# A change to a kernel

A Trainium2 kernel in raw Bass. Each change is traced through the code before it is run; then its result is given, and at the end why.

## The inputs

From the reference program:

~~~python
kernel_name = 'mk_conv_preact_d1_conv_nchw512_05ad7e'
_drawn_inputs = setup_inputs
def setup_inputs(seed: int = 0):
    np.random.seed(seed)
    _w = jnp.asarray
    def _rec_inputs():
        import jax
        import jax.numpy as jnp
        _gk = jax.random.key(seed)
        x = -8.268e-05 + 0.9999 * jax.random.normal(jax.random.fold_in(_gk, 1), (32, 512, 56, 56), jnp.float32)
        return x
    x = _rec_inputs()
    def _L0_conv_setup():
        import jax, jax.numpy as jnp
        import numpy as np
        IN_C = 512
        OUT_C = 512
        S = 1
        EPS = 1e-05
        key = jax.random.key(seed)
        k1, k2 = jax.random.split(key)
        x = jax.random.normal(k1, (32, IN_C, 56, 56), dtype=jnp.float32)
        conv = jax.random.normal(k2, (IN_C + (OUT_C - 1) * S, 1, 1), dtype=jnp.float32)
        gamma = jnp.ones((OUT_C,), dtype=jnp.float32)
        beta = jnp.zeros((OUT_C,), dtype=jnp.float32)
        return {'x': x, 'conv': conv, 'gamma': gamma, 'beta': beta}
    _L0_conv_all = _L0_conv_setup()
    _L0_conv_in = {k: v for k, v in _L0_conv_all.items() if k in ('conv', 'gamma', 'beta', )}
    del _L0_conv_all
    return {
        "x": x,
        "L0_conv_conv": _L0_conv_in["conv"],
        "L0_conv_gamma": _L0_conv_in["gamma"],
        "L0_conv_beta": _L0_conv_in["beta"],
    }
def setup_inputs(seed=0):
    import zlib
    import numpy as np
    out = dict(_drawn_inputs(seed))
    spreads = {'L0_conv_gamma': (1.0, 0.2), 'L0_conv_beta': (0.0, 0.1)}
    factors = {}
    for name, (base, spread) in spreads.items():
        noise = np.random.default_rng([zlib.crc32(name.encode()), seed]).standard_normal(out[name].shape)
        drawn = base * np.exp(spread * noise) if base else spread * noise
        out[name] = jnp.asarray(drawn.astype(out[name].dtype))
    for name, factor in factors.items():
        out[name] = (out[name] * factor).astype(out[name].dtype)
    return out
~~~

## The kernel

This version passes the check below. Parts that the changes do not touch are left out, as marked.

~~~python
from contextlib import ExitStack
import numpy as np
import concourse.bass as bass
from concourse import mybir
F32 = mybir.dt.float32
F16 = mybir.dt.float16
ALU = mybir.AluOpType
ACT = mybir.ActivationFunctionType
AX_X = mybir.AxisListType.X
P = 128
GROUPS = 32
GN_EPS = 1e-5
BN_EPS = 1e-5
G_SCALE = 64.0
W_MAX = 1024.0
SPILLED = (3, 6, 9, 12)
THREE = (1, 2, 3, 5, 6, 7, 9, 10, 11, 12)
LO_DVE = 2
THREE2 = (1, 4, 8, 11)
STORE_LAG = 4
def conv_block_kernel(nc, x, conv, gamma, beta, group_avg, out):
    B, C, S = x.shape
    CT = C // P
    NCH = 7
    N = S // NCH
    PAIRS = B // 2
    U = 2 * NCH
    WCOLS = (2 * CT - 1) * P
    DCOLS = (CT - 1) * P
    NBANK = 7
    TAPS = conv.shape[0]
    NSP = len(SPILLED)
    FORMED = [l for l in range(U) if l not in SPILLED]
    NF = len(FORMED)
    assert NF % 2 == 0 and FORMED[:2] == [0, 1]
    NT, NT2 = len(THREE), len(THREE2)
    CH = CT // 2
    YS = 2
    YT = NSP // YS
    SPLITS = 3
    assert NSP % YS == 0 and NT % 2 == 0 and set(SPILLED) <= set(THREE)
    def blocks_of(chunks, three):
        blocks = []
        for l in chunks:
            if l in three:
                blocks += [(l, "both", 0), (l, "both", 1), (l, "low", 0), (l, "high", 0), (l, "low", 1),
                           (l, "high", 1)]
            else:
                blocks += [(l, "whole", ot) for ot in range(CT)]
        first = [[b[0] for b in blocks].index(l) for l in chunks] + [len(blocks)]
        return blocks, first
    BLOCKS, FIRST = blocks_of(range(U), THREE)
    NB = len(BLOCKS)
    short = -NB % NBANK
    rounds = (NB + short) // NBANK
    BANK = [b for i in range(rounds)
            for b in range(NBANK - ((i + 1) * short // rounds - i * short // rounds))]
    assert len(BANK) == NB
    BLOCKS2, FIRST2 = blocks_of(FORMED, THREE2)
    NB2 = len(BLOCKS2)
    assert NB2 % (NBANK + 1) == 0 and set(THREE2) <= set(FORMED)
    SUMS = [(0, "low", 0), (2, "high", 0), (1, "low", 1), (3, "high", 1)]
    RESULTS = []
# ... lines 64 to 69 left out
    PLACE = {l: q + (U if offset else 0) for q, (l, offset) in enumerate(RESULTS)}
    RELEASE = [PLACE[FORMED[r - 2]] + 1 - 2 - (U if r < 2 else 0) for r in range(NF)]
# ... lines 72 to 74 left out
    y_scratch = nc.dram_tensor("y_scratch", (PAIRS, NSP, P, CT * N), F32, kind="Internal").ap()
# ... lines 76 to 78 left out
    with ExitStack() as ctx:
        def sb(name, shape, dt=F32):
            return ctx.enter_context(nc.sbuf_tensor(name, shape, dt))
        def sem(name):
            return ctx.enter_context(nc.semaphore(name))
        xbuf = sb("xbuf", [P, 2, CT, S])
        split = sb("split", [P, SPLITS, 2, CT + CH, N], F16)
        y_sb = sb("y_sb", [P, YS, CT, N])
        work = sb("work", [P, 5 * CT * N])
        hankel = work[:, 0:WCOLS]
        diffs = work[:, WCOLS:WCOLS + 2 * DCOLS].rearrange("p (a u) -> p a u", a=2)
        taps = work[:, WCOLS + 2 * DCOLS:WCOLS + 2 * DCOLS + TAPS]
        chunks = work[:, :].rearrange("p (i t n) -> p i t n", i=5, t=CT)
        y_tmp = chunks[:, 0]
        both_sb = chunks[:, 1].rearrange("p (a t) n -> p a t n", a=2)
        x_sum = chunks[:, 2].rearrange("p (a t) n -> p a t n", a=2)
        g2 = chunks[:, 0:2]
        r2 = chunks[:, 2:4]
        x_sum2 = chunks[:, 4].rearrange("p (a t) n -> p a t n", a=2)
        w_hi = sb("w_hi", [P, WCOLS], F16)
# ... lines 99 to 117 left out
        y_stats = sb("y_stats", [P, CT, NCH, 6])
# ... lines 119 to 130 left out
        banks = [ctx.enter_context(nc.psum_tensor(f"y_ps{i}", [P, 512], F32)) for i in range(NBANK)]
        stat_ps = ctx.enter_context(nc.psum_tensor("stat_ps", [P, 512], F32))
# ... lines 133 to 144 left out
        g_ready = sem("g_ready")
        hi_ready = sem("hi_ready")
        lo_ready = sem("lo_ready")
        lo1_ready = sem("lo1_ready")
        x_sum_ready = sem("x_sum_ready")
        sum_hi_ready = sem("sum_hi_ready")
        sum_lo_ready = sem("sum_lo_ready")
        y_done = sem("y_done")
        both_moved = sem("both_moved")
        y_summed = sem("y_summed")
        y_counted = sem("y_counted")
        y_out = [sem(f"y_out_{i}") for i in range(YS)]
        dve_link = sem("dve_link")
# ... lines 158 to 172 left out
        sum_ready = sem("sum_ready")
        out_done = [sem(f"out_done_{i}") for i in range(U)]
        block = ctx.enter_context(nc.Block())
        def cols(k):
            return slice(k * N, (k + 1) * N)
        @block.sync
        def _(sp):
            def at(view, i, base):
                return view[base] if type(i) is int else view[base:][i]
            def chunk(view, i, base, l):
                return at(view, i, base)[l // NCH][:, :, cols(l % NCH)]
            def load_x(i, base, l):
                h, k = l // NCH, l % NCH
                sp.dma_start(xbuf[:, h, :, cols(k)], chunk(x_v, i, base, l)).then_inc(x_in[h][k], 16)
            def store_y(i, base, l):
                spill = SPILLED.index(l)
                slot = spill % YS
                sp.wait_ge(y_summed, CT * (NT * (i + base) + THREE.index(l) + 1))
                sp.dma_start(at(y_v, i, base)[spill], y_sb[:, slot]).then_inc(y_out[slot], 16)
            for l in range(2):
                load_x(0, 0, l)
            sp.dma_start(taps, conv_rows).then_inc(conv_in, 16)
            sp.dma_start(hankel, hankel_src).then_inc(conv_in, 16)
            sp.dma_start(gavg[:, :], group_avg).then_inc(const_in, 16)
            with nc.allow_non_contiguous_dma(reason="two vectors of 512 values"):
                sp.dma_start(gam[:, :], gamma.rearrange("(t p) -> p t", p=P)).then_inc(const_in, 16)
                sp.dma_start(bet[:, :], beta.rearrange("(t p) -> p t", p=P)).then_inc(const_in, 16)
            for l in range(2, U):
                load_x(0, 0, l)
            def pair(i, base, first=False, last=False):
                for l in range(U):
                    lagged = (l - 2) % U
                    if lagged in SPILLED and not (first and l < 2):
                        store_y(i, base + (l - 2) // U, lagged)
                    sp.wait_ge(lo_ready, U * (i + base) + l + 1)
                    sp.wait_ge(lo1_ready, U * (i + base) + l + 1)
                    load_x(i, 0 if last else base + 1, l)
# ... lines 210 to 213 left out
            for l in range(U - 2, U):
                if l in SPILLED:
                    store_y(0, PAIRS - 1, l)
            def load_y(i, base, spill):
                sp.dma_start(y_sb[:, spill % YS], at(y_v, i, base)[spill]).then_inc(y_back[spill % YS], 16)
            for slot in range(YS):
                sp.wait_ge(y_out[slot], 16 * YT * PAIRS)
                sp.wait_ge(y_counted, CT * (U * (PAIRS - 1) + SPILLED[NSP - YS + slot] + 1))
                load_y(0, 0, slot)
            def store_out(i, base, q):
                l, offset = RESULTS[q]
                sp.wait_ge(sum_ready, U * (i + base) - 2 + q + 1)
                sp.dma_start(chunk(out_v, i, base + offset, l),
                             xbuf[:, l // NCH, :, cols(l % NCH)]).then_inc(out_done[l], 16)
            def reload_x(i, base, l):
                sp.wait_ge(out_done[l], 16 * (i + base))
                load_x(i, base, l)
            def pair2(i, base, first=False, last=False):
                for q in range(U):
                    if first and q < 2:
                        continue
                    store_out(i, base, q)
                    if RESULTS[q][0] in SPILLED:
                        spill = SPILLED.index(RESULTS[q][0]) + YS
                        if spill < NSP:
                            load_y(i, base, spill)
                        elif not last:
                            load_y(i, base + 1, spill - NSP)
                    if q >= STORE_LAG and not (first and q < STORE_LAG + 2):
                        l, offset = RESULTS[q - STORE_LAG]
                        if not (last and offset == 0):
                            reload_x(i, base + offset + 1, l)
                    if q < STORE_LAG and not first:
                        l, offset = RESULTS[q - STORE_LAG + U]
                        reload_x(i, base + offset, l)
# ... lines 249 to 257 left out
        def _(dve):
            v = nc.vector
            links = [0, 0]
            def link(ins):
                links[1] += 1
                ins.then_inc(dve_link, 1)
                dve.wait_ge(dve_link, links[0] + links[1])
# ... lines 265 to 270 left out
            def pass_wait(source):
                v.tensor_copy(fence[:, :], source)
# ... lines 273 to 277 left out
            def second_moments(image):
                dve.wait_ge(gm_ready, image + 1)
                link(v.tensor_copy(g_mean[:, :], stat_ps[:, 0:CT]))
                link(v.tensor_tensor(dev[:, :], x_mv[:, :, 0], g_mean[:, :], ALU.subtract))
                link(v.tensor_tensor(dev2[:, :], dev[:, :], dev[:, :], ALU.mult))
                v.tensor_tensor(g_e[:, :], x_mv[:, :, 1], dev2[:, :], ALU.add).then_inc(ge_ready, 1)
            def variance(image):
                dve.wait_ge(gv_ready, image + 1)
                v.tensor_scalar(g_var[:, :], stat_ps[:, CT:2 * CT], GN_EPS, None, ALU.add).then_inc(var_ready, 1)
# ... lines 287 to 291 left out
            def coefficients(image, h):
                dve.wait_ge(std_ready, image + 1)
                newton(g_r[:, :], g_t[:, :], g_var[:, :], g_std[:, :])
                link(v.scalar_tensor_tensor(coef[:, h, 0, :], g_r[:, :], G_SCALE, g_t[:, :], ALU.mult, ALU.mult))
                link(v.scalar_tensor_tensor(coef[:, h, 1, :], g_mean[:, :], -1.0, coef[:, h, 0, :],
                                            ALU.mult, ALU.mult))
                v.tensor_copy(coef_all[:, image], coef[:, h]).then_inc(coef_ready, 1)
            def make_lo(h, k, place, n):
                dve.wait_ge(hi_ready, n + 1)
                v.tensor_tensor(split[:, place, 1, 0:LO_DVE], xbuf[:, h, 0:LO_DVE, cols(k)],
                                split[:, place, 0, 0:LO_DVE],
                                ALU.subtract).then_inc(lo_ready, 1)
            def sum_y(j, l, first):
                t = THREE.index(l)
                y = y_sb[:, SPILLED.index(l) % YS] if l in SPILLED else y_tmp
                if l in SPILLED and not (first and SPILLED.index(l) < YS):
                    spill = SPILLED.index(l)
                    dve.wait_ge(y_out[spill % YS], 16 * (YT * j + spill // YS))
                if l not in SPILLED and not (first and l == 0):
                    dve.wait_ge(y_counted, CT * (U * j + l))
                for ot, kind, row in SUMS:
                    dve.wait_ge(both_moved, CH * (NT * j + t) + row + 1)
                    block = BLOCKS.index((l, kind, row))
                    dve.wait_ge(y_done, NB * j + block + 1)
                    v.tensor_tensor(y[:, ot, :], banks[BANK[block]][:, 0:N], both_sb[:, t % 2, row, :],
                                    ALU.add).then_inc(y_summed, 1)
            def count_y(j, l):
                if l in THREE:
                    y = y_sb[:, SPILLED.index(l) % YS] if l in SPILLED else y_tmp
                    for place, (ot, _, _) in enumerate(SUMS):
                        dve.wait_ge(y_summed, CT * (NT * j + THREE.index(l)) + place + 1)
                        v.bn_stats(y_stats[:, ot, l % NCH, :], y[:, ot, :]).then_inc(y_counted, 1)
                else:
                    for ot in range(CT):
                        block = FIRST[l] + ot
                        dve.wait_ge(y_done, NB * j + block + 1)
                        v.bn_stats(y_stats[:, ot, l % NCH, :],
                                   banks[BANK[block]][:, 0:N]).then_inc(y_counted, 1)
            def image_moments(image, n):
                dve.wait_ge(y_counted, CT * (n + 1))
                pass_wait(y_stats[:, 0, NCH - 1, 0:1])
                for ot in range(CT):
                    last = v.bn_aggr(y_mv1[:, ot, :], y_stats[:, ot, :, :].rearrange("p k s -> p (k s)"))
                link(last)
                return v.tensor_copy(y_mv[:, :, image, :], y_mv1[:, :, :])
            def set_up_kernel():
                dve.wait_ge(conv_in, 32)
                link(v.tensor_reduce(w_scale[:, 0:1], taps, AX_X, ALU.max, apply_absolute_value=True))
                link(v.tensor_scalar(w_scale[:, 0:1], w_scale[:, 0:1], 1e-15, 1.0 / W_MAX, ALU.max, ALU.mult))
# ... lines 341 to 361 left out
            coefficients(0, 0)
            links[0], links[1] = links[0] + links[1], 0
            prologue_links = links[0] - 1
            AHEAD = 11
            LAST = (NCH - 1 - AHEAD) % NCH
            PER_IMAGE = 1 + 3 + 4 + 2 + 1
            def pair(j, first=False, last=False):
                for l in range(U):
                    h, k = l // NCH, l % NCH
                    n = U * j + l
                    image = 2 * j + h
                    if k == 0:
                        links[0], links[1] = prologue_links + PER_IMAGE * image, int(first and h == 0)
                    counted = range(l + AHEAD, l + AHEAD + 1)
                    if first and l <= LAST:
                        left = U - NCH
                        counted = range(NCH + left * l // (LAST + 1), NCH + left * (l + 1) // (LAST + 1))
                    if first and l <= LAST:
                        make_lo(h, k, l % SPLITS, n)
                    for c in counted:
                        if not (last and c >= U):
                            stats = count_x(j + c // U, c % U)
                            if c % NCH == NCH - 1:
                                link(stats)
                                channel_moments(c % U // NCH)
                    ahead = not (last and h == 1)
                    behind = (l - 2) % U
                    if ahead and k == LAST + 3:
                        variance(image + 1)
                    if behind in THREE and not (first and l < 2):
                        sum_y(j + (l - 2) // U, behind, first and l >= 2)
                    if not (first and l <= LAST):
                        make_lo(h, k, l % SPLITS, n)
                    if not (first and l < 2):
                        count_y(j + (l - 2) // U, behind)
                    if ahead and k == LAST + 1:
                        second_moments(image + 1)
                    if ahead and k == LAST + 3:
                        coefficients(image + 1, 1 - h)
                        assert links[1] == PER_IMAGE
                    if k == 1 and not (first and h == 0):
                        image_moments(image - 1, n - 2)
            pair(0, first=True)
            with dve.Fori(1, PAIRS - 1) as j:
                pair(j)
            pair(PAIRS - 1, last=True)
            for l in range(U - 2, U):
                if l in THREE:
                    sum_y(PAIRS - 1, l, False)
                count_y(PAIRS - 1, l)
            links[0], links[1] = prologue_links + PER_IMAGE * (B - 1) + 1, 0
            link(image_moments(B - 1, U * PAIRS - 1))
            for ot in range(CT):
# ... lines 415 to 419 left out
            link(v.scalar_tensor_tensor(b_var[:, :], v_sum[:, :], 1.0 / B, m_mv[:, :, 1], ALU.mult, ALU.add))
            v.tensor_scalar(b_var[:, :], b_var[:, :], w_scale[:, 2:3], None, ALU.add).then_inc(bvar_ready, 1)
            def batch_coefficients():
                dve.wait_ge(bstd_ready, 1)
# ... lines 424 to 462 left out
            def pair2(j, first=False):
                for l in range(U):
                    done, offset = RESULTS[l]
                    if l in SPILLED:
                        add_spilled(j, l)
                        continue
                    r = FORMED.index(l)
                    if not (first and r < 2):
                        add_formed(j + offset, done)
                    make_lo2(NF * j + r, r % 2)
                    if first and r == 0:
                        batch_coefficients()
# ... lines 475 to 479 left out
        @block.gpsimd
        def _(pool):
            p = nc.gpsimd
            def pair(j, first=False):
                for l in range(U):
                    h, k, n = l // NCH, l % NCH, U * j + l
                    if l in THREE:
                        t = THREE.index(l)
                        pool.wait_ge(g_ready, n + 1)
                        if not (first and t < 2):
                            pool.wait_ge(sum_hi_ready, NT * j + t - 1)
                        p.tensor_tensor(x_sum[:, t % 2], xbuf[:, h, 0:CH, cols(k)], xbuf[:, h, CH:, cols(k)],
                                        ALU.add).then_inc(x_sum_ready, 1)
                        pool.wait_ge(sum_hi_ready, NT * j + t + 1)
                        p.tensor_tensor(split[:, l % SPLITS, 1, CT:], x_sum[:, t % 2],
                                        split[:, l % SPLITS, 0, CT:], ALU.subtract).then_inc(sum_lo_ready, 1)
                    pool.wait_ge(hi_ready, n + 1)
                    p.tensor_tensor(split[:, l % SPLITS, 1, LO_DVE:CT], xbuf[:, h, LO_DVE:, cols(k)],
                                    split[:, l % SPLITS, 0, LO_DVE:CT], ALU.subtract).then_inc(lo1_ready, 1)
            pool.wait_ge(w_ready, 1)
            pair(0, first=True)
            with pool.Fori(1, PAIRS) as j:
                pair(j)
            def pair2(j, first=False):
                for l in THREE2:
                    r, t = FORMED.index(l), THREE2.index(l)
                    pool.wait_ge(g2_ready, NF * j + r + 1)
                    if not (first and t < 2):
                        pool.wait_ge(sum_hi2_ready, NT2 * j + t - 1)
                    p.tensor_tensor(x_sum2[:, t % 2], g2[:, r % 2, 0:CH], g2[:, r % 2, CH:],
                                    ALU.add).then_inc(x_sum2_ready, 1)
                    pool.wait_ge(sum_hi2_ready, NT2 * j + t + 1)
                    p.tensor_tensor(split[:, r % 2, 1, CT:], x_sum2[:, t % 2], split[:, r % 2, 0, CT:],
                                    ALU.subtract).then_inc(sum_lo2_ready, 1)
            pair2(0, first=True)
            with pool.Fori(1, PAIRS) as j:
                pair2(j)
        @block.scalar
        def _(act):
            a = nc.scalar
            def std(image):
                act.wait_ge(var_ready, image + 1)
                a.activation(g_std[:, :], g_var[:, :], ACT.Sqrt).then_inc(std_ready, 1)
            def normalise(j, l):
                h, k = l // NCH, l % NCH
                if k == 0:
                    act.wait_ge(coef_ready, 2 * j + h + 1)
                for ct in range(CT):
                    last = a.activation(xbuf[:, h, ct, cols(k)], xbuf[:, h, ct, cols(k)], ACT.Identity,
                                        bias=coef[:, h, 1, ct:ct + 1], scale=coef[:, h, 0, ct:ct + 1])
                last.then_inc(g_ready, 1)
            def make_hi(j, l, first):
                h, k, n = l // NCH, l % NCH, U * j + l
                if l in THREE:
                    act.wait_ge(x_sum_ready, NT * j + THREE.index(l) + 1)
                if l >= SPLITS:
                    act.wait_ge(y_done, NB * j + FIRST[l - SPLITS + 1])
                elif not first:
                    before = max(c for c in range(U) if c % SPLITS == l)
                    act.wait_ge(y_done, NB * (j - 1) + FIRST[before + 1])
                if l in THREE:
                    a.copy(split[:, l % SPLITS, 0, CT:], x_sum[:, THREE.index(l) % 2]).then_inc(sum_hi_ready, 1)
                act.wait_ge(g_ready, n + 1)
                a.copy(split[:, l % SPLITS, 0, 0:CT], xbuf[:, h, :, cols(k)]).then_inc(hi_ready, 1)
            def move_both(j, l, reused):
                t = THREE.index(l)
                if reused:
                    act.wait_ge(y_summed, CT * (NT * j + t - 1))
                for row in range(CH):
                    block = BLOCKS.index((l, "both", row))
                    act.wait_ge(y_done, NB * j + block + 1)
                    a.copy(both_sb[:, t % 2, row, :], banks[BANK[block]][:, 0:N]).then_inc(both_moved, 1)
            std(0)
            normalise(0, 0)
            def pair(j, first=False, last=False):
                for l in range(U):
                    if (l - 2) % U in THREE and not (first and l < 2):
                        move_both(j + (l - 2) // U, (l - 2) % U, not (first and THREE.index((l - 2) % U) < 2))
                    make_hi(j, l, first)
                    ahead = not (last and l >= NCH)
                    if l % NCH == 5 and ahead:
                        std(2 * j + l // NCH + 1)
                    if not (last and l == U - 1):
                        normalise(j + (l + 1) // U, (l + 1) % U)
            pair(0, first=True)
            with act.Fori(1, PAIRS - 1) as j:
                pair(j)
            pair(PAIRS - 1, last=True)
            for l in range(U - 2, U):
                if l in THREE:
                    move_both(PAIRS - 1, l, True)
            def fetch_coefficients(image, h):
                a.copy(coef[:, h], coef_all[:, image]).then_inc(coef2_ready, 1)
            def normalise2(j, l):
                h, k, r = l // NCH, l % NCH, FORMED.index(l)
                act.wait_ge(x_in[h][k], 16 * (PAIRS + j + 1))
                for ct in range(CT):
                    last = a.activation(g2[:, r % 2, ct, :], xbuf[:, h, ct, cols(k)], ACT.Identity,
                                        bias=coef[:, h, 1, ct:ct + 1], scale=coef[:, h, 0, ct:ct + 1])
                last.then_inc(g2_ready, 1)
# ... lines 580 to 596 left out
                    tiles, func = [(ot, BLOCKS2.index((l, "both", row))) for ot, _, row in SUMS], ACT.Identity
                else:
                    tiles, func = [(ot, BLOCKS2.index((l, "whole", ot))) for ot in range(CT)], ACT.Relu
# ... lines 600 to 603 left out
            def pair2(j, first=False):
                for l in FORMED:
                    h, r = l // NCH, FORMED.index(l)
                    if r == 0 or FORMED[r - 1] // NCH != h:
                        fetch_coefficients(2 * j + h, h)
                        act.wait_ge(coef2_ready, 2 * j + h + 1)
                    n = NF * j + r
                    if not (first and r < 2):
                        act.wait_ge(lo2_ready, n - 1)
                    normalise2(j, l)
                    if first and r == 2:
                        act.wait_ge(bn_ready, 1)
                    if not (first and r < 2):
                        done, offset = RESULTS[l]
                        relu(j + offset, done, first and r < 4)
                    make_hi2(j, l, first)
                    if first and r == 0:
                        act.wait_ge(bvar_ready, 1)
                        a.activation(b_std[:, :], b_var[:, :], ACT.Sqrt).then_inc(bstd_ready, 1)
            act.wait_ge(y_done, NB * PAIRS)
            act.wait_ge(y_counted, CT * U * PAIRS)
            pair2(0, first=True)
            with act.Fori(1, PAIRS) as j:
                pair2(j)
# ... lines 628 to 630 left out
        def _(pe):
            t = nc.tensor
            def group_means(image):
                pe.wait_ge(mv_ready, image + 1)
                t.matmul(stat_ps[:, 0:CT], gavg[:, :], x_mv[:, :, 0], start=True, stop=True).then_inc(gm_ready, 1)
            def group_variances(image):
                pe.wait_ge(ge_ready, image + 1)
                t.matmul(stat_ps[:, CT:2 * CT], gavg[:, :], g_e[:, :], start=True, stop=True).then_inc(gv_ready, 1)
            def form(ps, place, ot):
                for ct in range(CT):
                    tile = slice((ct + ot) * P, (ct + ot + 1) * P)
                    hi, lo = split[:, place, 0, ct, :], split[:, place, 1, ct, :]
                    t.matmul(ps, w_hi[:, tile], hi, start=(ct == 0), stop=False)
                    t.matmul(ps, w_hi[:, tile], lo, start=False, stop=False)
                    last = t.matmul(ps, w_lo[:, tile], hi, start=False, stop=(ct == CT - 1))
                return last
            def form_half(ps, place, kind, row):
                if kind == "both":
                    base, w = CT, [(w[:, CH * P:]) for w in (w_hi, w_lo)]
                else:
                    side = int(kind == "high")
                    base, w = side * CH, [w[:, side] for w in (d_hi, d_lo)]
                for c in range(CH):
                    tile = slice((c + row) * P, (c + row + 1) * P)
                    hi, lo = split[:, place, 0, base + c, :], split[:, place, 1, base + c, :]
                    t.matmul(ps, w[0][:, tile], hi, start=(c == 0), stop=False)
                    t.matmul(ps, w[0][:, tile], lo, start=False, stop=False)
                    last = t.matmul(ps, w[1][:, tile], hi, start=False, stop=(c == CH - 1))
                return last
            def products(j, l, first, next_image):
                pe.wait_ge(lo_ready, U * j + l + 1)
                pe.wait_ge(lo1_ready, U * j + l + 1)
                if l in THREE:
                    pe.wait_ge(sum_lo_ready, NT * j + THREE.index(l) + 1)
                for block in range(FIRST[l], FIRST[l + 1]):
                    if block == FIRST[l] + 2 and next_image is not None:
                        group_variances(next_image)
                    earlier = [b for b in range(block) if BANK[b] == BANK[block]]
                    before = [b for b in range(NB) if BANK[b] == BANK[block]]
                    if earlier:
                        bank_free(j, earlier[-1])
                    elif not first:
                        bank_free(j - 1, before[-1])
                    _, kind, row = BLOCKS[block]
                    ps = banks[BANK[block]][:, 0:N]
                    place = l % SPLITS
                    mm = form(ps, place, row) if kind == "whole" else form_half(ps, place, kind, row)
                    mm.then_inc(y_done, 1)
            def bank_free(j, block):
                l, kind, row = BLOCKS[block]
                if kind == "whole":
                    pe.wait_ge(y_counted, CT * (U * j + l) + row + 1)
                elif kind == "both":
                    pe.wait_ge(both_moved, CH * (NT * j + THREE.index(l)) + row + 1)
                else:
                    place = [(kind, row) == (k, r) for _, k, r in SUMS].index(True)
                    pe.wait_ge(y_summed, CT * (NT * j + THREE.index(l)) + place + 1)
            def products2(j, r, first):
                pe.wait_ge(lo2_ready, NF * j + r + 1)
                if FORMED[r] in THREE2:
                    pe.wait_ge(sum_lo2_ready, NT2 * j + THREE2.index(FORMED[r]) + 1)
                for block in range(FIRST2[r], FIRST2[r + 1]):
                    if block >= len(banks2):
                        bank2_free(j, block - len(banks2))
                    elif not first:
                        bank2_free(j - 1, block - len(banks2) + NB2)
                    _, kind, row = BLOCKS2[block]
                    ps = banks2[block % len(banks2)][:, 0:N]
                    mm = form(ps, r % 2, row) if kind == "whole" else form_half(ps, r % 2, kind, row)
                    mm.then_inc(y2_done, 1)
            def bank2_free(j, block):
                l, kind, row = BLOCKS2[block]
                tiles = CT * (NF * j + FORMED.index(l))
                if kind == "whole":
                    pe.wait_ge(relu_ready, tiles + row + 1)
                elif kind == "both":
                    pe.wait_ge(relu_ready, tiles + 1 + max(p for p, s in enumerate(SUMS) if s[2] == row))
                else:
                    place = [(kind, row) == (k, r) for _, k, r in SUMS].index(True)
                    pe.wait_ge(bn_summed, CT * (NT2 * j + THREE2.index(l)) + place + 1)
            pe.wait_ge(const_in, 48)
            group_means(0)
            group_variances(0)
            pe.wait_ge(w_ready, 1)
            def pair(j, first=False, last=False):
                for l in range(U):
                    h, k = l // NCH, l % NCH
                    if k == 2 and not (last and h == 1):
                        group_means(2 * j + h + 1)
                    products(j, l, first, 2 * j + h + 1 if k == 3 and not (last and h == 1) else None)
            pair(0, first=True)
            with pe.Fori(1, PAIRS - 1) as j:
                pair(j)
            pair(PAIRS - 1, last=True)
            pe.wait_ge(y_counted, CT * U * PAIRS)
            def pair2(j, first=False):
                for r in range(NF):
                    products2(j, r, first)
# ... lines 729 to 731 left out
def kernel(x, L0_conv_conv, L0_conv_gamma, L0_conv_beta):
    import concourse.bacc as bacc
    from concourse.bass_utils import run_bass_kernel_spmd
    B, C, H, W = x.shape
# ... lines 736 to 745 left out
    aps = [nc.dram_tensor(n, a.shape, F32, kind="ExternalInput").ap() for n, a in arrays.items()]
    out = nc.dram_tensor("out", (B, C, H * W), F32, kind="ExternalOutput").ap()
# ... lines 748 to 751 left out
~~~

## The check

Each version is built for the chip and then run in the instruction-level simulator with its race detector on. The run must end, and the outputs must be finite and agree with the reference within bounds. A version can fail by a data race, a semaphore race, a deadlock, NaN or inf, wrong values, a read of memory that it has not written, or a refusal by the build. The simulator fills memory that was never written with NaN and refuses most reads of bytes that still belong to an earlier tile.

## Change 1, to the kernel above

~~~diff
--- before.py
+++ after.py
@@ -14,9 +14,9 @@
 G_SCALE = 64.0
 W_MAX = 1024.0
 SPILLED = (3, 6, 9, 12)
-THREE = (1, 2, 3, 5, 6, 7, 9, 10, 11, 12)
 LO_DVE = 2
 THREE2 = (1, 4, 8, 11)
+AHEAD = 12
 STORE_LAG = 4
 def conv_block_kernel(nc, x, conv, gamma, beta, group_avg, out):
     B, C, S = x.shape
@@ -33,12 +33,13 @@
     FORMED = [l for l in range(U) if l not in SPILLED]
     NF = len(FORMED)
     assert NF % 2 == 0 and FORMED[:2] == [0, 1]
-    NT, NT2 = len(THREE), len(THREE2)
+    NT2 = len(THREE2)
     CH = CT // 2
     YS = 2
     YT = NSP // YS
     SPLITS = 3
-    assert NSP % YS == 0 and NT % 2 == 0 and set(SPILLED) <= set(THREE)
+    LAST = (NCH - 1 - AHEAD) % NCH
+    assert NSP % YS == 0 and 2 * CH * U % NBANK == 0
     def blocks_of(chunks, three):
         blocks = []
         for l in chunks:
@@ -49,13 +50,6 @@
                 blocks += [(l, "whole", ot) for ot in range(CT)]
         first = [[b[0] for b in blocks].index(l) for l in chunks] + [len(blocks)]
         return blocks, first
-    BLOCKS, FIRST = blocks_of(range(U), THREE)
-    NB = len(BLOCKS)
-    short = -NB % NBANK
-    rounds = (NB + short) // NBANK
-    BANK = [b for i in range(rounds)
-            for b in range(NBANK - ((i + 1) * short // rounds - i * short // rounds))]
-    assert len(BANK) == NB
     BLOCKS2, FIRST2 = blocks_of(FORMED, THREE2)
     NB2 = len(BLOCKS2)
     assert NB2 % (NBANK + 1) == 0 and set(THREE2) <= set(FORMED)
@@ -89,9 +83,7 @@
         diffs = work[:, WCOLS:WCOLS + 2 * DCOLS].rearrange("p (a u) -> p a u", a=2)
         taps = work[:, WCOLS + 2 * DCOLS:WCOLS + 2 * DCOLS + TAPS]
         chunks = work[:, :].rearrange("p (i t n) -> p i t n", i=5, t=CT)
-        y_tmp = chunks[:, 0]
-        both_sb = chunks[:, 1].rearrange("p (a t) n -> p a t n", a=2)
-        x_sum = chunks[:, 2].rearrange("p (a t) n -> p a t n", a=2)
+        x_sum = chunks[:, 4].rearrange("p (a t) n -> p a t n", a=2)
         g2 = chunks[:, 0:2]
         r2 = chunks[:, 2:4]
         x_sum2 = chunks[:, 4].rearrange("p (a t) n -> p a t n", a=2)
@@ -149,9 +141,10 @@
         x_sum_ready = sem("x_sum_ready")
         sum_hi_ready = sem("sum_hi_ready")
         sum_lo_ready = sem("sum_lo_ready")
+        both_done = sem("both_done")
+        seeded = sem("seeded")
         y_done = sem("y_done")
-        both_moved = sem("both_moved")
-        y_summed = sem("y_summed")
+        y_moved = sem("y_moved")
         y_counted = sem("y_counted")
         y_out = [sem(f"y_out_{i}") for i in range(YS)]
         dve_link = sem("dve_link")
@@ -173,6 +166,9 @@
         sum_ready = sem("sum_ready")
         out_done = [sem(f"out_done_{i}") for i in range(U)]
         block = ctx.enter_context(nc.Block())
+        ORDER = [0, 2, 1, 3]
+        def bank(l, place):
+            return banks[(CT * l + place) % NBANK]
         def cols(k):
             return slice(k * N, (k + 1) * N)
         @block.sync
@@ -187,7 +183,7 @@
             def store_y(i, base, l):
                 spill = SPILLED.index(l)
                 slot = spill % YS
-                sp.wait_ge(y_summed, CT * (NT * (i + base) + THREE.index(l) + 1))
+                sp.wait_ge(y_moved, CT * (NSP * (i + base) + spill + 1))
                 sp.dma_start(at(y_v, i, base)[spill], y_sb[:, slot]).then_inc(y_out[slot], 16)
             for l in range(2):
                 load_x(0, 0, l)
@@ -218,7 +214,6 @@
                 sp.dma_start(y_sb[:, spill % YS], at(y_v, i, base)[spill]).then_inc(y_back[spill % YS], 16)
             for slot in range(YS):
                 sp.wait_ge(y_out[slot], 16 * YT * PAIRS)
-                sp.wait_ge(y_counted, CT * (U * (PAIRS - 1) + SPILLED[NSP - YS + slot] + 1))
                 load_y(0, 0, slot)
             def store_out(i, base, q):
                 l, offset = RESULTS[q]
@@ -301,32 +296,14 @@
                 v.tensor_tensor(split[:, place, 1, 0:LO_DVE], xbuf[:, h, 0:LO_DVE, cols(k)],
                                 split[:, place, 0, 0:LO_DVE],
                                 ALU.subtract).then_inc(lo_ready, 1)
-            def sum_y(j, l, first):
-                t = THREE.index(l)
-                y = y_sb[:, SPILLED.index(l) % YS] if l in SPILLED else y_tmp
-                if l in SPILLED and not (first and SPILLED.index(l) < YS):
-                    spill = SPILLED.index(l)
-                    dve.wait_ge(y_out[spill % YS], 16 * (YT * j + spill // YS))
-                if l not in SPILLED and not (first and l == 0):
-                    dve.wait_ge(y_counted, CT * (U * j + l))
-                for ot, kind, row in SUMS:
-                    dve.wait_ge(both_moved, CH * (NT * j + t) + row + 1)
-                    block = BLOCKS.index((l, kind, row))
-                    dve.wait_ge(y_done, NB * j + block + 1)
-                    v.tensor_tensor(y[:, ot, :], banks[BANK[block]][:, 0:N], both_sb[:, t % 2, row, :],
-                                    ALU.add).then_inc(y_summed, 1)
-            def count_y(j, l):
-                if l in THREE:
-                    y = y_sb[:, SPILLED.index(l) % YS] if l in SPILLED else y_tmp
-                    for place, (ot, _, _) in enumerate(SUMS):
-                        dve.wait_ge(y_summed, CT * (NT * j + THREE.index(l)) + place + 1)
-                        v.bn_stats(y_stats[:, ot, l % NCH, :], y[:, ot, :]).then_inc(y_counted, 1)
-                else:
-                    for ot in range(CT):
-                        block = FIRST[l] + ot
-                        dve.wait_ge(y_done, NB * j + block + 1)
-                        v.bn_stats(y_stats[:, ot, l % NCH, :],
-                                   banks[BANK[block]][:, 0:N]).then_inc(y_counted, 1)
+            def count_y(j, l, rows):
+                for place in range(2 * rows[0], 2 * rows[-1] + 2):
+                    ot, tile = ORDER[place], CT * (U * j + l) + place
+                    ps = bank(l, place)[:, 0:N]
+                    dve.wait_ge(y_done, tile + 1)
+                    if l in SPILLED:
+                        v.tensor_copy(y_sb[:, SPILLED.index(l) % YS, ot, :], ps).then_inc(y_moved, 1)
+                    v.bn_stats(y_stats[:, ot, l % NCH, :], ps).then_inc(y_counted, 1)
             def image_moments(image, n):
                 dve.wait_ge(y_counted, CT * (n + 1))
                 pass_wait(y_stats[:, 0, NCH - 1, 0:1])
@@ -362,8 +339,6 @@
             coefficients(0, 0)
             links[0], links[1] = links[0] + links[1], 0
             prologue_links = links[0] - 1
-            AHEAD = 11
-            LAST = (NCH - 1 - AHEAD) % NCH
             PER_IMAGE = 1 + 3 + 4 + 2 + 1
             def pair(j, first=False, last=False):
                 for l in range(U):
@@ -388,12 +363,15 @@
                     behind = (l - 2) % U
                     if ahead and k == LAST + 3:
                         variance(image + 1)
-                    if behind in THREE and not (first and l < 2):
-                        sum_y(j + (l - 2) // U, behind, first and l >= 2)
+                    if not (first and l < 2):
+                        if behind in SPILLED and not (first and SPILLED.index(behind) < YS):
+                            spill = SPILLED.index(behind)
+                            dve.wait_ge(y_out[spill % YS], 16 * (YT * (j + (l - 2) // U) + spill // YS))
+                        count_y(j + (l - 2) // U, behind, [0])
                     if not (first and l <= LAST):
                         make_lo(h, k, l % SPLITS, n)
                     if not (first and l < 2):
-                        count_y(j + (l - 2) // U, behind)
+                        count_y(j + (l - 2) // U, behind, [1])
                     if ahead and k == LAST + 1:
                         second_moments(image + 1)
                     if ahead and k == LAST + 3:
@@ -406,9 +384,7 @@
                 pair(j)
             pair(PAIRS - 1, last=True)
             for l in range(U - 2, U):
-                if l in THREE:
-                    sum_y(PAIRS - 1, l, False)
-                count_y(PAIRS - 1, l)
+                count_y(PAIRS - 1, l, range(CH))
             links[0], links[1] = prologue_links + PER_IMAGE * (B - 1) + 1, 0
             link(image_moments(B - 1, U * PAIRS - 1))
             for ot in range(CT):
@@ -480,26 +456,31 @@
         @block.gpsimd
         def _(pool):
             p = nc.gpsimd
-            def pair(j, first=False):
+            def sum_x(j, l, first):
+                n = U * j + l
+                pool.wait_ge(g_ready, n + 1)
+                if not (first and l < 2):
+                    pool.wait_ge(sum_hi_ready, n - 1)
+                    pool.wait_ge(sum_lo_ready, n - 1)
+                p.tensor_tensor(x_sum[:, l % 2], xbuf[:, l // NCH, 0:CH, cols(l % NCH)],
+                                xbuf[:, l // NCH, CH:, cols(l % NCH)], ALU.add).then_inc(x_sum_ready, 1)
+            def pair(j, first=False, last=False):
                 for l in range(U):
                     h, k, n = l // NCH, l % NCH, U * j + l
-                    if l in THREE:
-                        t = THREE.index(l)
-                        pool.wait_ge(g_ready, n + 1)
-                        if not (first and t < 2):
-                            pool.wait_ge(sum_hi_ready, NT * j + t - 1)
-                        p.tensor_tensor(x_sum[:, t % 2], xbuf[:, h, 0:CH, cols(k)], xbuf[:, h, CH:, cols(k)],
-                                        ALU.add).then_inc(x_sum_ready, 1)
-                        pool.wait_ge(sum_hi_ready, NT * j + t + 1)
-                        p.tensor_tensor(split[:, l % SPLITS, 1, CT:], x_sum[:, t % 2],
-                                        split[:, l % SPLITS, 0, CT:], ALU.subtract).then_inc(sum_lo_ready, 1)
+                    if not (last and l == U - 1):
+                        sum_x(j + (l + 1) // U, (l + 1) % U, first and l + 1 < U)
+                    pool.wait_ge(sum_hi_ready, n + 1)
+                    p.tensor_tensor(split[:, l % SPLITS, 1, CT:], x_sum[:, l % 2],
+                                    split[:, l % SPLITS, 0, CT:], ALU.subtract).then_inc(sum_lo_ready, 1)
                     pool.wait_ge(hi_ready, n + 1)
                     p.tensor_tensor(split[:, l % SPLITS, 1, LO_DVE:CT], xbuf[:, h, LO_DVE:, cols(k)],
                                     split[:, l % SPLITS, 0, LO_DVE:CT], ALU.subtract).then_inc(lo1_ready, 1)
             pool.wait_ge(w_ready, 1)
+            sum_x(0, 0, True)
             pair(0, first=True)
-            with pool.Fori(1, PAIRS) as j:
+            with pool.Fori(1, PAIRS - 1) as j:
                 pair(j)
+            pair(PAIRS - 1, last=True)
             def pair2(j, first=False):
                 for l in THREE2:
                     r, t = FORMED.index(l), THREE2.index(l)
@@ -528,46 +509,44 @@
                     last = a.activation(xbuf[:, h, ct, cols(k)], xbuf[:, h, ct, cols(k)], ACT.Identity,
                                         bias=coef[:, h, 1, ct:ct + 1], scale=coef[:, h, 0, ct:ct + 1])
                 last.then_inc(g_ready, 1)
-            def make_hi(j, l, first):
-                h, k, n = l // NCH, l % NCH, U * j + l
-                if l in THREE:
-                    act.wait_ge(x_sum_ready, NT * j + THREE.index(l) + 1)
+            def make_sum_hi(j, l, first):
+                act.wait_ge(x_sum_ready, U * j + l + 1)
                 if l >= SPLITS:
-                    act.wait_ge(y_done, NB * j + FIRST[l - SPLITS + 1])
+                    act.wait_ge(y_done, CT * (U * j + l - SPLITS + 1))
                 elif not first:
                     before = max(c for c in range(U) if c % SPLITS == l)
-                    act.wait_ge(y_done, NB * (j - 1) + FIRST[before + 1])
-                if l in THREE:
-                    a.copy(split[:, l % SPLITS, 0, CT:], x_sum[:, THREE.index(l) % 2]).then_inc(sum_hi_ready, 1)
-                act.wait_ge(g_ready, n + 1)
-                a.copy(split[:, l % SPLITS, 0, 0:CT], xbuf[:, h, :, cols(k)]).then_inc(hi_ready, 1)
-            def move_both(j, l, reused):
-                t = THREE.index(l)
-                if reused:
-                    act.wait_ge(y_summed, CT * (NT * j + t - 1))
-                for row in range(CH):
-                    block = BLOCKS.index((l, "both", row))
-                    act.wait_ge(y_done, NB * j + block + 1)
-                    a.copy(both_sb[:, t % 2, row, :], banks[BANK[block]][:, 0:N]).then_inc(both_moved, 1)
+                    act.wait_ge(y_done, CT * (U * (j - 1) + before + 1))
+                a.copy(split[:, l % SPLITS, 0, CT:], x_sum[:, l % 2]).then_inc(sum_hi_ready, 1)
+            def make_hi(j, l):
+                act.wait_ge(g_ready, U * j + l + 1)
+                a.copy(split[:, l % SPLITS, 0, 0:CT], xbuf[:, l // NCH, :, cols(l % NCH)]).then_inc(hi_ready, 1)
+            def seed(j, l, row, first=False):
+                tile = CT * (U * j + l) + 2 * row
+                act.wait_ge(both_done, CH * (U * j + l) + row + 1)
+                if not (first and CT * l + 2 * row + 1 < NBANK):
+                    act.wait_ge(y_counted, tile + 2 - NBANK)
+                a.copy(bank(l, 2 * row + 1)[:, 0:N], bank(l, 2 * row)[:, 0:N]).then_inc(seeded, 1)
             std(0)
             normalise(0, 0)
+            normalise(0, 1)
             def pair(j, first=False, last=False):
                 for l in range(U):
-                    if (l - 2) % U in THREE and not (first and l < 2):
-                        move_both(j + (l - 2) // U, (l - 2) % U, not (first and THREE.index((l - 2) % U) < 2))
-                    make_hi(j, l, first)
-                    ahead = not (last and l >= NCH)
-                    if l % NCH == 5 and ahead:
+                    if not (first and l < 2):
+                        seed(j + (l - 2) // U, (l - 2) % U, 1, first)
+                    make_sum_hi(j, l, first)
+                    make_hi(j, l)
+                    if not (first and l < 1):
+                        seed(j + (l - 1) // U, (l - 1) % U, 0, first)
+                    if l % NCH == LAST + 3 and not (last and l >= NCH):
                         std(2 * j + l // NCH + 1)
-                    if not (last and l == U - 1):
-                        normalise(j + (l + 1) // U, (l + 1) % U)
+                    if not (last and l >= U - 2):
+                        normalise(j + (l + 2) // U, (l + 2) % U)
             pair(0, first=True)
             with act.Fori(1, PAIRS - 1) as j:
                 pair(j)
             pair(PAIRS - 1, last=True)
-            for l in range(U - 2, U):
-                if l in THREE:
-                    move_both(PAIRS - 1, l, True)
+            for l, row in ((U - 2, 1), (U - 1, 0), (U - 1, 1)):
+                seed(PAIRS - 1, l, row)
             def fetch_coefficients(image, h):
                 a.copy(coef[:, h], coef_all[:, image]).then_inc(coef2_ready, 1)
             def normalise2(j, l):
@@ -620,8 +599,7 @@
                     if first and r == 0:
                         act.wait_ge(bvar_ready, 1)
                         a.activation(b_std[:, :], b_var[:, :], ACT.Sqrt).then_inc(bstd_ready, 1)
-            act.wait_ge(y_done, NB * PAIRS)
-            act.wait_ge(y_counted, CT * U * PAIRS)
+            act.wait_ge(y_done, CT * U * PAIRS)
             pair2(0, first=True)
             with act.Fori(1, PAIRS) as j:
                 pair2(j)
@@ -644,7 +622,7 @@
                     t.matmul(ps, w_hi[:, tile], lo, start=False, stop=False)
                     last = t.matmul(ps, w_lo[:, tile], hi, start=False, stop=(ct == CT - 1))
                 return last
-            def form_half(ps, place, kind, row):
+            def form_half(ps, place, kind, row, add=False):
                 if kind == "both":
                     base, w = CT, [(w[:, CH * P:]) for w in (w_hi, w_lo)]
                 else:
@@ -653,38 +631,25 @@
                 for c in range(CH):
                     tile = slice((c + row) * P, (c + row + 1) * P)
                     hi, lo = split[:, place, 0, base + c, :], split[:, place, 1, base + c, :]
-                    t.matmul(ps, w[0][:, tile], hi, start=(c == 0), stop=False)
-                    t.matmul(ps, w[0][:, tile], lo, start=False, stop=False)
-                    last = t.matmul(ps, w[1][:, tile], hi, start=False, stop=(c == CH - 1))
+                    t.matmul(ps, w[0][:, tile], hi, start=(c == 0 and not add), stop=False, skip_group_check=add)
+                    t.matmul(ps, w[0][:, tile], lo, start=False, stop=False, skip_group_check=add)
+                    last = t.matmul(ps, w[1][:, tile], hi, start=False, stop=(c == CH - 1), skip_group_check=add)
                 return last
-            def products(j, l, first, next_image):
-                pe.wait_ge(lo_ready, U * j + l + 1)
-                pe.wait_ge(lo1_ready, U * j + l + 1)
-                if l in THREE:
-                    pe.wait_ge(sum_lo_ready, NT * j + THREE.index(l) + 1)
-                for block in range(FIRST[l], FIRST[l + 1]):
-                    if block == FIRST[l] + 2 and next_image is not None:
-                        group_variances(next_image)
-                    earlier = [b for b in range(block) if BANK[b] == BANK[block]]
-                    before = [b for b in range(NB) if BANK[b] == BANK[block]]
-                    if earlier:
-                        bank_free(j, earlier[-1])
-                    elif not first:
-                        bank_free(j - 1, before[-1])
-                    _, kind, row = BLOCKS[block]
-                    ps = banks[BANK[block]][:, 0:N]
-                    place = l % SPLITS
-                    mm = form(ps, place, row) if kind == "whole" else form_half(ps, place, kind, row)
-                    mm.then_inc(y_done, 1)
-            def bank_free(j, block):
-                l, kind, row = BLOCKS[block]
-                if kind == "whole":
-                    pe.wait_ge(y_counted, CT * (U * j + l) + row + 1)
-                elif kind == "both":
-                    pe.wait_ge(both_moved, CH * (NT * j + THREE.index(l)) + row + 1)
-                else:
-                    place = [(kind, row) == (k, r) for _, k, r in SUMS].index(True)
-                    pe.wait_ge(y_summed, CT * (NT * j + THREE.index(l)) + place + 1)
+            def both(j, l, row, first):
+                n = U * j + l
+                if row == 0:
+                    pe.wait_ge(sum_lo_ready, n + 1)
+                if not (first and CT * l + 2 * row < NBANK):
+                    pe.wait_ge(y_counted, CT * n + 2 * row + 1 - NBANK)
+                form_half(bank(l, 2 * row)[:, 0:N], l % SPLITS, "both", row).then_inc(both_done, 1)
+            def low_and_high(j, l, row):
+                n = U * j + l
+                if row == 0:
+                    pe.wait_ge(lo_ready, n + 1)
+                    pe.wait_ge(lo1_ready, n + 1)
+                pe.wait_ge(seeded, CH * n + row + 1)
+                for i, kind in enumerate(("low", "high")):
+                    form_half(bank(l, 2 * row + i)[:, 0:N], l % SPLITS, kind, row, add=True).then_inc(y_done, 1)
             def products2(j, r, first):
                 pe.wait_ge(lo2_ready, NF * j + r + 1)
                 if FORMED[r] in THREE2:
@@ -712,12 +677,23 @@
             group_means(0)
             group_variances(0)
             pe.wait_ge(w_ready, 1)
+            for ps in banks:
+                t.matmul(ps[:, 0:N], w_hi[:, 0:P], w_hi[:, 0:N], start=True, stop=True)
             def pair(j, first=False, last=False):
                 for l in range(U):
                     h, k = l // NCH, l % NCH
-                    if k == 2 and not (last and h == 1):
-                        group_means(2 * j + h + 1)
-                    products(j, l, first, 2 * j + h + 1 if k == 3 and not (last and h == 1) else None)
+                    ahead = not (last and h == 1)
+                    for row in range(CH):
+                        if row + 1 < CH:
+                            both(j, l, row + 1, first)
+                        elif not (last and l == U - 1):
+                            both(j + (l + 1) // U, (l + 1) % U, 0, first and l + 1 < U)
+                        if k == LAST and row == 0 and ahead:
+                            group_means(2 * j + h + 1)
+                        if k == LAST + 1 and row == 1 and ahead:
+                            group_variances(2 * j + h + 1)
+                        low_and_high(j, l, row)
+            both(0, 0, 0, True)
             pair(0, first=True)
             with pe.Fori(1, PAIRS - 1) as j:
                 pair(j)
~~~

### Trace

1. The diff in order.
- Constants: `THREE` goes, `AHEAD` becomes 12 at module level, `LAST` becomes (6-12)%7 = 1 (it was 2). A new assert requires 2*2*14 % 7 == 0, which holds.
- `BLOCKS`, `FIRST`, `NB` and `BANK` go.
- SBUF: `y_tmp` and `both_sb` go, and `x_sum` moves to chunk 4 of `work`.
- Semaphores: `both_done`, `seeded` and `y_moved` come in. `both_moved` and `y_summed` go.
- `ORDER` and `bank(l, place)` = `banks[(4l+place) % 7]` are new.
- SP: `store_y` waits `y_moved`. The `y_counted` wait before `load_y` goes.
- DVE: `sum_y` goes. `count_y` copies spilled tiles to `y_sb` and counts from PSUM. The caller in `pair` waits `y_out`. The tail calls `count_y(PAIRS - 1, l, range(CH))`.
- GpSimd: `sum_x` runs one chunk ahead, for every chunk.
- ACT: `make_sum_hi`, `make_hi` and `seed`; `normalise` runs two ahead; the final `y_counted` wait goes.
- PE: `form_half(add=True)`, `both`, `low_and_high`, and seven initial matmuls.

2. Does adding matmuls onto an ACT-written bank give the right sum? The seven initial matmuls have `start=True` over columns 0:448 of every bank. The Trainium skill's PSUM page says that matmul writes set the written bits, that ScalarE writes leave them alone, and that a matmul without the first flag adds where the bit is set. Every later `start=True` write covers the same 448 columns. The seeded bank therefore accumulates. The operand `w_hi[:, 0:N]` lies within 896 columns, and `w_ready` is waited first. This closes.

3. Do the tiles match their rows? Places 0 to 3 are low 0, high 0, low 1, high 1, and `ORDER` maps them to ot 0, 2, 1, 3, exactly as in `SUMS`. `y_done` rises in that order, and a pair holds 56 tiles, a multiple of 7, so the banks line up across pairs.

4. Are the banks free when rewritten? `both` at tile t waits `y_counted >= t-6`, so tile t-7 has been counted. For (2,0), t=8 and the wait is 2, which means tile 1. `seed` writes tile+1 and waits `tile + 2 - 7`, so tile-6 has been counted, the earlier user of that bank. `low_and_high` waits `seeded >= 2n+row+1`. The seeds run (0,0), (0,1), (1,0) and so on, matching that count. The copy to `y_sb` precedes `bn_stats` on the strict-FIFO Vector queue. No bank conflict is seen.

5. Can the new interleaving deadlock where a pair wraps? Chunk 0 reuses split slot 0 from chunk 12, and chunk 1 reuses slot 1 from chunk 13. At ACT trip 1, `seed(13,1)` precedes `make_sum_hi(1)`, which waits for all of chunk 13. PE needs `both(0,0)` before `low_and_high(13,1)`. That needs `sum_lo` of chunk 0 (ACT trip 0) and `y_counted` through tile 49 of the preceding pair (DVE trip 0). Both precede ACT trip 1's blocking wait. At trip 0, chunk 12 needs `seed(12,1)`, issued just before, and `sum_lo` of 13, whose pool trip needs `normalise` of the next chunk 0, done at ACT trip 12. No cycle.

6. Do the moved statistics stall? Channel moments come at k=1, PE means at k=1 and second moments at k=2. PE variances come at k=2 row 1, `variance` at k=4 and ACT `std` at k=4. `normalise` of the next image comes at k=5, after coefficients at k=4. For k=2, PE passes `both(3,0)`, which needs tile 5 counted, reached by DVE trip 3, before its trip-4 wait on `gv_ready`. In the first pair trips 0 and 1 count chunks 7–9 and 10–13. Link counts are 1+1+3+4+2 = 11 for the first image, and 11 for later ones. These close; `count_x` and `channel_moments` are left out.

7. Is `x_sum` safe? `sum_x(n)` waits `sum_hi_ready >= n-1` and `sum_lo_ready >= n-1`, so both readers of chunk n-2 are finished. Chunk 4 of `work` starts at element 7168, beyond the taps, which end at 896+768+1023 = 2687. In the second pass `x_sum2` takes the same bytes after `g2_ready`, which follows the full `y_done`. Closed.

8. What did the removed waits protect? SP's and ACT's `y_counted` waits guarded `bn_stats` reads of `y_sb` and `y_tmp`. Those reads now come from PSUM, so these two removals close. The removed `sum_y` also held `dve.wait_ge(y_out[spill % YS], ...)` before writing `y_sb`. Unless something else orders it, the first write to a reused `y_sb` slot still needs that wait, whichever caller of `count_y` makes it.

9. In `pair` the replacement sits before `count_y(..., [0])`. In the last pair (j=15), chunk 6 is spill 1, slot 1, and waits `y_out[1] >= 16*(2*15+0)` = 480. Chunk 9 is spill 2, slot 0, and waits `y_out[0] >= 496`. Chunk 12, spill 3, slot 1, ought to wait `y_out[1] >= 496`. In a middle pair this occurs at the next pair's trip 0, where `behind` is 12.

10. After `pair(PAIRS - 1, last=True)` chunk 12 is handled by the tail: `for l in range(U - 2, U): count_y(PAIRS - 1, l, range(CH))`. `count_y` waits only `y_done`, then writes `y_sb[:, 1, ot, :]`. The old tail called `sum_y(PAIRS - 1, l, False)`, which held the 496 wait. The new one has none.

11. Does something else order the write after the store of chunk 6? SP issues that store at trip 8 and increments `y_out[1]` on completion, 480 to 496. DVE never waits 496 on it in the first pass. `y_done`, `seeded`, `lo_ready` and `y_moved` come from engines that do not wait for the store either. SP waits `y_out[1]` only before `load_y`, at 512. The reload DMAs issued later do not help: no engine waits for them before the tail's write. In the last pair `count_x` for c >= 14 is skipped as well. The DMA read of slot 1 and the tail's `tensor_copy` write to it are therefore unordered.

12. The weighing: banks, seeds, split slots and deadlock candidates close. The tail write to `y_sb` slot 1 while pair 15's chunk-6 store may still be reading it lacks any ordering on every schedule, even if timing usually hides it. A race detector that follows semaphores is expected to report this pair of accesses.

Verdict before the run: it fails with a data race (chance of passing: 6 in 100).

### Result

The version failed with a data race.

~~~text
RaceCondition: Single-core race (core 0)
WRITE(y_sb) without proper synchronization with prior op READ(y_sb) that updates y_out_1 to 496, but this WRITE only waited on y_out_1 >= 480. The prior op is SDMA packets on HWDGE queue of SP (qSPDynamicHW) engines 0,1,2,3,4,5,6,7,8,9,10,11,12,13,14,15 (#298 on engine 0).
Prior Instruction I-333 :  SP DMACopy wait:S[y_moved]>=248 out=[dt.float32@y_scratch_set+13991936:[[1792, 128], [1, 1792]]] in=[dt.float32@y_sb_set+1792:[[3584, 128], [1, 1792]]] queue=qSPDynamicHW mode=Copy oob_is_err=True cce_op=AluOpType.bypass single_packet=False ant_dge_precooked=True  update:S[y_out_1]+=16
Current Instruction I-1881 : DVE TensorCopy wait:S[y_done]>=889 out=[dt.float32@y_sb_set+1792:[[3584, 128], [1, 448]]] in=[dt.float32@y_ps6_set:[[512, 128], [1, 448]]]  update:S[y_moved]++1
~~~

## Trying a fix

Step 10 found this fault. In the message, DVE's I-1881 waits `y_done` 889 = 4*(14*15+12)+1, the first tile of chunk 12 in pair 15. SP's I-333 waits `y_moved` 248 = 4*(4*15+2), the chunk 6 store that brings `y_out_1` to 496. The tail needs that wait.

~~~diff
--- before.py
+++ after.py
@@ -385,4 +385,7 @@
             pair(PAIRS - 1, last=True)
             for l in range(U - 2, U):
+                if l in SPILLED:
+                    spill = SPILLED.index(l)
+                    dve.wait_ge(y_out[spill % YS], 16 * (YT * (PAIRS - 1) + spill // YS))
                 count_y(PAIRS - 1, l, range(CH))
             links[0], links[1] = prologue_links + PER_IMAGE * (B - 1) + 1, 0
~~~

For chunk 12 the tail now waits `y_out[1] >= 16*(2*15+1)` = 496 before its first write to `y_sb` slot 1. SP issues the chunk 6 store at trip 8 of the last pair, needing only `y_moved` 248, so no cycle is visible. Chunk 13 is not spilled. The remaining risk is a second fault in PSUM seeding, the lookahead across pairs or the second pass that the early stop hid. Chance of passing: 83 in 100.

The patched version passed the check.

The run confirms that the tail wait closes the reported race and that no second failure follows; the patched version was not run on a chip. The patch cures the fault. It gives up the overlap of the chunk 6 store with the tail's first copy. "needing only `y_moved` 248" is false: trip 8 of SP also follows trip 7's waits for `lo_ready` and `lo1_ready` at 14·15+7+1 = 218, which close no cycle.

## Why change 1 failed

The rule that decides the case: a DVE write to a `y_sb` slot must be ordered after the last DMA that read the slot has finished; its full semaphore count shows that, reached by a wait of DVE itself or by a chain of waits through another engine. Before the change the tail's `sum_y(PAIRS - 1, l, False)` held that wait.

A chip has the same hazard: the Trainium skill's DMA page says only the full semaphore count shows a transfer finished. A late store could spill some of chunk 12's values as chunk 6's.

The trace in hindsight. The forecast of a data race was right, and steps 8 to 11 decided it. 

Step 6 rests partly on the left-out `count_x`, `channel_moments` and `newton`; its link total of 11 agrees with `PER_IMAGE`. Step 12's "timing usually hides it" is a guess, not run. The patched version keeps the bank order, the seeds and the wrap order, so its pass settles the doubts of steps 2 to 6 for the simulator only.

To carry over. When a wait is moved out of a removed helper into one caller, list every caller that still writes the buffer, the tail after the loop included, and compute the DMA semaphore value that must be reached before each reuses its slot; put the wait back wherever nothing else already orders the write after that value.
